# A change to a kernel

A Trainium2 kernel in raw Bass. Each change is traced through the code before it is run; then its result is given, and at the end why.

## The inputs

From the reference program:

~~~python
kernel_name = 'mk_seq_preln_d4_jaxref_r8_a78c78'
~~~

The reference program's inputs, by name, type and shape:

~~~text
L0_attn_x: float32 [16, 256, 128]
L0_attn_Wq: float32 [128, 1024]
L0_attn_Wk: float32 [128, 1024]
L0_attn_Wv: float32 [128, 1024]
L0_attn_Wg: float32 [128, 1024]
L0_attn_Wo: float32 [1024, 128]
L0_attn_w1: float32 [128, 342]
L0_attn_w2: float32 [128, 342]
L0_attn_w3: float32 [342, 128]
L0_attn_g_attn: float32 [128]
L0_attn_g_ffn: float32 [128]
L0_ffn_weight: float32 [128, 128]
L0_ffn_bias: float32 [128]
L1_attn_Wq: float32 [128, 128]
L1_attn_bq: float32 [128]
L1_attn_Wk: float32 [128, 128]
L1_attn_bk: float32 [128]
L1_attn_Wv: float32 [128, 128]
L1_attn_bv: float32 [128]
L1_attn_Wo: float32 [128, 128]
L1_attn_bo: float32 [128]
L1_ffn_wg: float32 [128, 8]
L1_ffn_w1: float32 [8, 128, 512]
L1_ffn_b1: float32 [8, 512]
L1_ffn_w2: float32 [8, 512, 128]
L1_ffn_b2: float32 [8, 128]
L2_attn_Wq: float32 [128, 128]
L2_attn_Wk: float32 [128, 128]
L2_attn_Wv: float32 [128, 128]
L2_attn_Wo: float32 [128, 128]
L2_ffn_ln1_g: float32 [128]
L2_ffn_ln1_b: float32 [128]
L2_ffn_w1: float32 [512, 128]
L2_ffn_b1: float32 [512]
L2_ffn_ln2_g: float32 [512]
L2_ffn_ln2_b: float32 [512]
L2_ffn_w2: float32 [128, 512]
L2_ffn_b2: float32 [128]
L3_attn_ln_gamma: float32 [128]
L3_attn_ln_beta: float32 [128]
L3_attn_W_in: float32 [128, 512]
L3_attn_b_in: float32 [512]
L3_attn_conv_w: float32 [4, 256]
L3_attn_conv_b: float32 [256]
L3_attn_W_x: float32 [256, 96]
L3_attn_W_dt: float32 [64, 256]
L3_attn_b_dt: float32 [256]
L3_attn_A_log: float32 [256, 16]
L3_attn_D: float32 [256]
L3_attn_W_out: float32 [256, 128]
L3_attn_b_out: float32 [128]
L3_ffn_router_w: float32 [128, 8]
L3_ffn_router_b: float32 [8]
L3_ffn_w1: float32 [8, 128, 512]
L3_ffn_b1: float32 [8, 512]
L3_ffn_w2: float32 [8, 512, 128]
L3_ffn_b2: float32 [8, 128]
L3_ffn_ln_g: float32 [128]
L3_ffn_ln_b: float32 [128]
~~~

## The kernel

This version passes the check below. Parts that the changes do not touch are left out, as marked.

~~~python
from contextlib import ExitStack
import concourse.bass as bass
import numpy as np
from concourse import mybir
F32 = mybir.dt.float32
BF16 = mybir.dt.bfloat16
I32 = mybir.dt.int32
U32 = mybir.dt.uint32
ALU = mybir.AluOpType
ACT = mybir.ActivationFunctionType
AXX = mybir.AxisListType.X
ds = bass.ds
P = 128
SEQ = 256
NSEQ = 16
NTILE = NSEQ * SEQ // P
# ... lines 17 to 21 left out
def wait_apart(eng, g, sem, value):
# ... lines 23 to 25 left out
    if eng is g.pool:
        eng.tensor_tensor(scrap, g.ones[:, 0:1], g.ones[:, 0:1], ALU.mult)
# ... lines 28 to 52 left out
def constants():
    c = {}
    t = np.arange(P)
# ... lines 56 to 58 left out
    same = (t // blk) == (u // blk)
    mid = np.where(same & (loc_t >= half) & (loc_u >= half) & (u <= t), 1.0, 0.0)
    mid -= np.where(same & (loc_t < half) & (loc_u < half) & (u > t), 1.0, 0.0)
    upto = np.where(u <= t, 1.0, 0.0)
    def from_to(a, b):
        return np.where((t.T >= a) & (t.T < b), 1.0, 0.0).reshape(P, 1)
    both = [from_to(half, blk), from_to(blk, blk + half)]
    first = both + [from_to(half, P), from_to(blk + half, P)]
    second = both + [from_to(0, half), from_to(0, blk + half)]
    c["gate_sums"] = np.stack([np.concatenate([mid] + ends, 1) for ends in (first, second)], 1)
# ... lines 69 to 74 stand in the diff
    spare = np.zeros((E_N * CAP1, ROW), np.int32)
    spare[:, P] = RESULTS + np.arange(E_N * CAP1)
    c["spare_rows"] = spare.view(np.float32)
    c["expert_order"] = np.broadcast_to(8.0 - np.arange(8), (P, 8))
    freq = np.exp(np.arange(0, 8, 2, dtype=np.float32) * np.float32(-np.log(10000.0) / 8))
    ang = (np.arange(SEQ, dtype=np.float32)[:, None] * freq).T
    rope = np.zeros((HD, RH, SEQ), np.float32)
    rope[0::2], rope[1::2] = np.cos(ang)[:, None, :], -np.sin(ang)[:, None, :]
    c["rope"] = rope.reshape(P, SEQ)
    c["max_rows"] = np.where((u % 64 < 24) & (u % 8 == np.arange(8)), 1.0, 0.0)
    r = u - DR
    c["part_sum"] = np.where((r >= 0) & (r < 3 * NS) & (r % NS == np.arange(NS)), 1.0, 0.0)
    c["part_signs"] = np.concatenate([np.where((r >= n * NS) & (r < 3 * NS), -1.0, 0.0) for n in (1, 2)], 1)
    own = np.where(t <= u, 0.0, -3e38)
    c["causal"] = np.concatenate([own, np.zeros((P, P)), own], 1)
    return {k: np.ascontiguousarray(v if v.dtype == np.int32 else v.astype(np.float32)) for k, v in c.items()}
# ... lines 91 to 94 left out
def load(nc, g):
    g.loaded = nc.alloc_semaphore("loaded")
    sig = Signals(nc, "load")
    sb = Space(nc, "load")
# ... lines 99 to 102 left out
    with nc.Block() as block:
# ... lines 104 to 108 left out
        def _(pool):
            pool.memset(g.ident[:, :], 0.0).then_inc(made, 1)
            pool.memset(g.neg_half[:, :], -0.5)
            pool.memset(g.ones[:, :], 1.0)
            pool.memset(g.zeros[:, :], 0.0)
            pool.wait_ge(made, 1)
            pool.affine_select(out=g.ident[:, :], in_=g.ident[:, :], compare_op=ALU.not_equal, fill=1.0,
# ... lines 116 to 126 left out
class Norm:
    def __init__(self, g, sb, sig, eps2=None):
# ... lines 129 to 134 left out
    def vector(self, dve):
# ... lines 136 to 139 left out
        if self.eps2 is None:
# ... lines 141 to 149 left out
    def gpsimd(self, pool):
# ... lines 151 to 153 left out
        if self.eps2 is not None:
# ... lines 155 to 162 left out
    def __init__(self, g, sb, sig, n=2):
# ... lines 164 to 179 left out
def gla(nc, g):
    sb, sig = Space(nc, "gla"), Signals(nc, "gla")
    pb = g.pb
    QK, PREP, EX, SC, OB = (pb[0], pb[2]), (pb[1], pb[7]), pb[3], pb[4:6], pb[6]
    R = range(2)
# ... lines 185 to 234 left out
        before = ORDER[i]
# ... lines 236 to 242 left out
    def pe_item(pe, s, k, item):
# ... lines 244 to 250 left out
        if kind == "h":
            pe.wait_ge(hn_ready, s + 1)
            for t in range(2):
                ins = pe.transpose(PB[:, t * P:(t + 1) * P], hn[:, t, :], g.ident[:, :])
# ... lines 255 to 279 left out
    def act_item(act, s, k, item):
# ... lines 281 to 290 left out
        if kind == "k" or kind == "q":
            psum, done, summed = (k_psum, ksq_ready, kss_ready) if kind == "k" else (q_psum, qsq_ready, qss_ready)
# ... lines 293 to 297 left out
            act.activation(sq[:, :], PB[:, :], ACT.Square).then_inc(done, 1)
# ... lines 299 to 304 left out
    def dve_item(dve, s, k, item):
# ... lines 306 to 315 left out
        if kind == "k" or kind == "q":
            done, summed = (ksq_ready, kss_ready) if kind == "k" else (qsq_ready, qss_ready)
            dve.wait_ge(done, s * 4 + (c + 1))
            dve.tensor_reduce(ss[:, int(kind == "k"), c // 2, (c % 2) * 8:(c % 2 + 1) * 8],
                              sq[:, :].rearrange("p (h d) -> p h d", d=DK), AXX, ALU.add).then_inc(summed, 1)
        if kind == "v":
# ... lines 322 to 324 left out
            dve.tensor_tensor(chunk_out(vs[k], c).rearrange("p (h d) -> p h d", d=DK),
                              PB[:, :].rearrange("p (h d) -> p h d", d=DK),
                              rnk[:, c // 2, (c % 2) * 8:(c % 2 + 1) * 8].unsqueeze(2).broadcast_to([P, 8, DK]),
# ... lines 328 to 404 left out
    def dve_factors(dve, s, hp):
# ... lines 406 to 409 left out
        def factor(t, col, n):
            return e[:, t, P + col:P + col + n].unsqueeze(2).broadcast_to([P, n, 64])
        def of_tiles(col):
            return e[:, :, P + col:P + col + 1].broadcast_to([P, 2, 64])
# ... lines 414 to 422 left out
    def dve_seen(dve, s, hp):
        b = hp % 2
        wait_apart(dve, g, s_psum, at(s, hp))
        for hd in range(2):
            dve.copy_predicated(sT[b][:, hd, 0:2 * P], g.seen[:, :], SC[hd][:, 0:2 * P]).then_inc(sc_ready, 1)
# ... lines 428 to 432 left out
    def turns(eng, start, body, end):
        for step in range(HP):
            start(eng, step)
        body(eng, 0, 0, 1)
        with eng.Fori(0, NSEQ // 2 - 1) as i:
# ... lines 438 to 475 left out
    with nc.Block() as block:
# ... lines 477 to 482 left out
        def _(dve):
# ... lines 484 to 486 left out
            dve.tensor_copy(identb[:, :], g.ident[:, :])
            dve.tensor_tensor(heads[:, :], g.ident[:, 0:16], g.ident[:, 16:32], ALU.add).then_inc(headed, 1)
            dve.wait_ge(headed, 1)
            dve.tensor_tensor(heads[:, :], heads[:, :], g.ident[:, 32:48], ALU.add).then_inc(headed, 1)
            dve.wait_ge(headed, 2)
            dve.tensor_copy(sel[:, :, :], heads[:, :].unsqueeze(2).broadcast_to([P, HEADS, DK]))
            for b in R:
                for t in (sT[b],):
                    flat = t[tuple([slice(None)] * len(t.shape))]
                    ins = dve.memset(flat, 0.0)
# ... lines 497 to 504 left out
        def _(pool):
# ... lines 506 to 512 left out
            def scales(s):
                for j, out, summed, bounded, done in ((1, rnk[:, :, :], kss_ready, kmax_ready, rnk_ready),
# ... lines 515 to 518 left out
                    pool.tensor_tensor(out, ss[:, j, :, :], halves(g.neg_half[:, 0:2 * HEADS]), ALU.pow)\
                        .then_inc(done, 1)
# ... lines 521 to 531 left out
            nothing = halves(g.zeros[:, 0:2 * HEADS])
            with pool.Fori(0, NSEQ // 2) as i:
# ... lines 534 to 551 left out
def swiglu(nc, g):
    sb, sig = Space(nc, "ffn"), Signals(nc, "ffn")
# ... lines 554 to 574 left out
    with nc.Block() as block:
# ... lines 576 to 581 left out
        def _(dve):
# ... lines 583 to 633 left out
            with dve.Fori(0, NSEQ // 2 - 1) as i:
# ... lines 635 to 640 left out
        def _(pool):
            with pool.Fori(0, NSEQ // 2) as i:
# ... lines 643 to 647 left out
        def _(act):
# ... lines 649 to 666 left out
            with act.Fori(0, NSEQ // 2 - 1) as i:
# ... lines 668 to 670 left out
        def _(pe):
            pe.wait_ge(prep, 2)
            def tokens(i):
                for u in U:
# ... lines 675 to 677 left out
                    for h in range(2):
                        ins = pe.transpose(T[u][:, h * P:(h + 1) * P], hn[u][:, h, :], g.ident[:, :])
# ... lines 680 to 702 left out
            with pe.Fori(1, NSEQ // 2 - 1) as i:
# ... lines 704 to 713 left out
    def step(self, f, apart=None):
        for u in self.items:
            if self.n:
                if apart:
                    wait_apart(self.eng, apart, self.sems[u], self.i * self.per + self.n)
                else:
                    self.eng.wait_ge(self.sems[u], self.i * self.per + self.n)
            f(u).then_inc(self.sems[u], 1)
        self.n += 1
# ... lines 723 to 726 left out
        ins = dve.tensor_scalar(out[:, h, :], g.x[:, ds(s * (2 * P) + h * P, P)], mean_of(g, s * 2 + h),
                                scale_of(scale, s * 2 + h), ALU.subtract, ALU.mult)
    return ins
MX_STEPS = 12
def mx_quantise(chain, x, y, amax, sc, z, r, t, n):
# ... lines 732 to 735 left out
    def wide(ap):
        return ap.unsqueeze(2).broadcast_to([P, n, 32])
    chain.step(lambda u: dve.tensor_reduce(amax[u][:, :], blocks(x[u]), AXX, ALU.max, apply_absolute_value=True))
    chain.step(lambda u: dve.tensor_scalar(sc[u][:, :], amax[u][:, :], float(np.float32(1 / 7.5)) / 8, 1e-30 / 8,
# ... lines 740 to 754 left out
    def ties(u):
        for k in range(3):
            ins = dve.tensor_scalar(t[u][:, k, 0:w], z[u][:, k, 0:w], 0.5 * 2 ** k, float(2 ** k), ALU.is_ge, ALU.mult)
# ... lines 758 to 764 left out
def mx_linear(nc, g):
    sb, sig = Space(nc, "mx"), Signals(nc, "mx")
# ... lines 767 to 783 left out
    with nc.Block() as block:
        @block.vector
        def _(dve):
# ... lines 787 to 793 left out
            flat = [xn[u][:, :, :].rearrange("p a b -> p (a b)") for u in U]
            def quantised(i):
# ... lines 796 to 800 left out
                mx_quantise(ch, flat, y, amax, sc, z, r, t, 8)()
# ... lines 802 to 811 left out
            with dve.Fori(0, NSEQ // 2 - 1) as i:
# ... lines 813 to 819 left out
        def _(act):
            with act.Fori(0, NSEQ // 2) as i:
# ... lines 822 to 825 left out
        def _(pe):
            pe.wait_ge(wq_steps, MX_STEPS + 2)
            pe.transpose(T[0][:, 0:P], g.mx_w[:, :], g.ident[:, :]).then_inc(wT_psum, 1)
            pe.wait_ge(wT_ready, 1)
            def product(i):
                for u in U:
                    pe.wait_ge(steps[u], i * (MX_STEPS + 3) + MX_STEPS + 3)
                    for h in range(2):
                        ins = pe.transpose(T[u][:, h * P:(h + 1) * P], xn[u][:, h, :], g.ident[:, :])
                    ins.then_inc(xT_psum[u], 1)
                for u in U:
# ... lines 837 to 839 left out
                    for h in range(2):
                        o = O[u][:, h * P:(h + 1) * P]
                        pe.matmul(o, xT[u][:, h * P:(h + 1) * P], wT[:, :], start=True, stop=False)
                        ins = pe.matmul(o, g.ones[0:1, :], g.mx_b[:, :], start=False, stop=True)
                    ins.then_inc(o_psum[u], 1)
            product(0)
            with pe.Fori(1, NSEQ // 2) as i:
# ... lines 847 to 849 left out
def causal_attention(nc, g):
    sb, sig = Space(nc, "ca"), Signals(nc, "ca")
# ... lines 852 to 854 left out
    QS = float(P) ** -0.5
# ... lines 856 to 874 left out
    with nc.Block() as block:
        @block.vector
        def _(dve):
# ... lines 878 to 884 left out
            def attended(i, more=True):
# ... lines 886 to 892 left out
                for u in U:
                    dve.wait_ge(sm_ready[u], i + 1)
                    dve.tensor_reduce(mx[u][:, 0:1], sm[u][:, 0:P], AXX, ALU.max)
                    dve.tensor_reduce(mx[u][:, 1:2], sm[u][:, P:3 * P], AXX, ALU.max).then_inc(mx_ready[u], 1)
# ... lines 897 to 923 left out
            with dve.Fori(0, NSEQ // 2 - 1) as i:
# ... lines 925 to 930 left out
        def _(act):
# ... lines 932 to 936 left out
            def attended(i, more=True):
# ... lines 938 to 942 left out
                for u in U:
                    act.wait_ge(nmx_ready[u], i + 1)
                    act.activation(sm[u][:, 0:P], sm[u][:, 0:P], ACT.Exp, bias=mx[u][:, 0:1],
                                   accum_out=sums[u][:, 0:1])
                    act.activation(sm[u][:, P:3 * P], sm[u][:, P:3 * P], ACT.Exp, bias=mx[u][:, 1:2],
                                   accum_out=sums[u][:, 1:2]).then_inc(p_ready[u], 1)
# ... lines 949 to 954 left out
            with act.Fori(0, NSEQ // 2 - 1) as i:
# ... lines 956 to 958 left out
        def _(pe):
            def tokens(i):
                for u in U:
                    pe.wait_ge(xn_ready[u], i + 1)
                    for h in range(2):
                        ins = pe.transpose(B[u][3][:, h * P:(h + 1) * P], xn[u][:, h, :], g.ident[:, :])
                    ins.then_inc(xT_psum[u], 1)
            def attended(i, more=True):
                for u in U:
# ... lines 968 to 973 left out
                    for h in range(2):
                        o = B[u][2][:, h * P:(h + 1) * P]
                        pe.matmul(o, xT[u][:, h * P:(h + 1) * P], g.l1_Wv[:, :], start=True, stop=False)
                        ins = pe.matmul(o, g.ones[0:1, :], g.l1_bv[:, :], start=False, stop=True)
# ... lines 978 to 983 left out
                for u in U:
                    pe.wait_ge(p_ready[u], i + 1)
                    for j in range(3):
                        ins = pe.transpose(B[u][0][:, j * P:(j + 1) * P], sm[u][:, j * P:(j + 1) * P], g.ident[:, :])
# ... lines 988 to 1005 left out
            with pe.Fori(1, NSEQ // 2 - 1) as i:
                attended(i)
            attended(NSEQ // 2 - 1, False)
    sb.close()
    sig.close()
E_N, HID = 8, 512
HC = HID // P
GT = 4
NGROUP = NTILE // GT
TOKENS = NTILE * P
CAP1 = 2 * ((TOKENS + E_N - 1) // E_N)
# ... lines 1017 to 1022 stand in the diff
    norm = Norm(g, sb, sig)
    xn = [sb(f"xn{u}", [P, 2, P]) for u in U]
    xT = [sb(f"xT{u}", [P, SEQ]) for u in U]
    rows = [g.xT[:, :], sb("rows", [P, NTILE * ROW])[:, :]]
    lg = sb("lg", [P, NTILE * E_N])
    xn_ready, xT_psum, xT_ready, kept0, kept1, lg_psum, lg_ready = (
        sig("xn", 2), sig("xTp", 2), sig("xT", 2), sig("kept0", 2), sig("kept1", 2), sig("lgp", 2), sig("lg", 2))
    T = [g.pb[2 * u] for u in U]
    L = [g.pb[2 * u + 1] for u in U]
    a3 = [sb(f"a{k}", [P, NTILE, E_N]) for k in range(8)]
    b2 = [sb(f"b{k}", [P, NTILE]) for k in range(6)]
    total = sb("total", [P, 3, NTILE * E_N])
    done, exp_ready, oh_ready, cum_psum, cum_ready = sig("done"), sig("exp"), sig("oh"), sig("cump"), sig("cum")
# ... lines 1036 to 1051 stand in the diff
        return ap[:, :].unsqueeze(2).broadcast_to([P, NTILE, E_N])
    def per_expert(ap):
        return ap.unsqueeze(1).broadcast_to([P, NTILE, E_N])
    def row_ids(k):
        return rows[k].rearrange("p (t c) -> p t c", c=ROW)[:, :, P].bitcast(I32)
    with nc.Block() as block:
        @block.vector
        def _(dve):
            norm.vector(dve)
            for k in range(2):
                dve.tensor_copy(row_ids(k), g.ids[:, k, :])
            def logits(i):
# ... lines 1064 to 1068 left out
                for u in U:
                    dve.wait_ge(lg_psum[u], i + 1)
                    dve.tensor_copy(lg[:, ds(i * (4 * E_N) + u * 2 * E_N, 2 * E_N)], L[u][:, 0:2 * E_N])\
                        .then_inc(lg_ready[u], 1)
            logits(0)
            with dve.Fori(1, NSEQ // 2) as i:
                logits(i)
            n = [0]
            def step(ins):
                n[0] += 1
                ins.then_inc(done, 1)
                dve.wait_ge(done, n[0])
            for u in U:
                dve.wait_ge(lg_ready[u], NSEQ // 2)
            lg3 = lg[:, :].rearrange("p (t e) -> p t e", e=E_N)
            pr, oh1, oh2, tmp, val, hit, over, even = a3
            m, s1, p1, p2, w1, w2 = b2
            step(dve.tensor_reduce(m[:, :], lg3, AXX, ALU.max))
            step(dve.tensor_tensor(pr[:, :, :], lg3, per_tile(m), ALU.subtract))
            dve.tensor_scalar(base[:, :], g.expert_order[:, :], -float(cap), 8.0 * cap - 1.0, ALU.mult, ALU.add)
            dve.tensor_scalar(spare[:, :, :], g.ids[:, :, :], float(E_N * cap), None, ALU.add)
            dve.wait_ge(exp_ready, 1)
            step(dve.tensor_reduce(s1[:, :], pr[:, :, :], AXX, ALU.add))
            step(dve.reciprocal(s1[:, :], s1[:, :]))
            step(dve.tensor_tensor(pr[:, :, :], pr[:, :, :], per_tile(s1), ALU.mult))
            for oh, top in ((oh1, p1), (oh2, p2)):
                step(dve.tensor_reduce(top[:, :], pr[:, :, :], AXX, ALU.max))
                step(dve.tensor_tensor(tmp[:, :, :], pr[:, :, :], per_tile(top), ALU.is_equal))
                step(dve.tensor_tensor(tmp[:, :, :], tmp[:, :, :], per_expert(g.expert_order[:, :]), ALU.mult))
                step(dve.tensor_reduce(m[:, :], tmp[:, :, :], AXX, ALU.max))
                step(dve.tensor_tensor(oh[:, :, :], tmp[:, :, :], per_tile(m), ALU.is_equal))
                if oh is oh1:
                    step(dve.scalar_tensor_tensor(out=pr[:, :, :], in0=oh[:, :, :], scalar=-2.0, in1=pr[:, :, :],
                                                  op0=ALU.mult, op1=ALU.add))
            step(dve.tensor_tensor(m[:, :], p1[:, :], p2[:, :], ALU.add))
            step(dve.reciprocal(m[:, :], m[:, :]))
            step(dve.tensor_tensor(w1[:, :], p1[:, :], m[:, :], ALU.mult))
            step(dve.tensor_tensor(w2[:, :], p2[:, :], m[:, :], ALU.mult))
# ... lines 1107 to 1140 stand in the diff
            else:
                dve.tensor_copy(hit[:, :, :], oh1[:, :, :]).then_inc(oh_ready, 1)
            def queued(k, oh, wk, chosen, place):
                step(dve.tensor_tensor(chosen, chosen, oh[:, :, :], ALU.mult))
                step(dve.tensor_tensor(place, place, per_expert(base[:, :]), ALU.add))
                step(dve.tensor_tensor(place, place, chosen, ALU.mult))
                step(dve.tensor_reduce(ok[:, :], chosen, AXX, ALU.add))
                step(dve.tensor_reduce(m[:, :], place, AXX, ALU.add))
                step(dve.tensor_tensor(g.gate[:, k, :], wk[:, :], ok[:, :], ALU.mult))
                step(dve.tensor_scalar(ok[:, :], ok[:, :], -1.0, 1.0, ALU.mult, ALU.add))
# ... lines 1151 to 1153 left out
            for k in range(2):
                dve.wait_ge(cum_psum, k + 1)
                step(dve.tensor_copy(total[:, 0, :], tot_bank[:, 0:256]))
                step(dve.tensor_copy(total[:, 2, :], cum_bank[:, 0:256]))
                tv = total[:, :, :].rearrange("p k (t e) -> p k t e", e=E_N)
                for e in range(E_N):
                    ins = dve.tensor_tensor_scan(tv[:, 1, :, e], tv[:, 0, :, e], g.zeros[:, 0:NTILE], 0.0,
                                                 ALU.add, ALU.add)
                step(ins)
                step(dve.tensor_copy(small[1 + k][:, :], tv[:, 1, NTILE - 1, :]))
                step(dve.tensor_tensor(total[:, 1, :], total[:, 1, :], total[:, 0, :], ALU.subtract))
                place = total[:, 2, :].rearrange("p (t e) -> p t e", e=E_N)
                step(dve.tensor_tensor(total[:, 2, :], total[:, 2, :], total[:, 1, :], ALU.add))
                if k:
                    step(dve.tensor_tensor(place, place, per_expert(small[1][:, :]), ALU.add))
                if not by_weight:
                    step(dve.tensor_scalar(tmp[:, :, :], place, cap + 0.5, None, ALU.is_le))
                    queued(k, (oh1, oh2)[k], (w1, w2)[k], tmp[:, :, :], place)
                elif k == 0:
                    step(dve.tensor_tensor(place2[:, :], total[:, 2, :], flat(over), ALU.mult))
                else:
                    step(dve.tensor_scalar(tmp[:, :, :], place, cap + 0.5, None, ALU.is_le))
                    step(dve.tensor_tensor(tmp[:, :, :], tmp[:, :, :], even[:, :, :], ALU.mult))
                    step(dve.tensor_tensor(place, place, tmp[:, :, :], ALU.mult))
                    step(dve.tensor_tensor(place2[:, :], place2[:, :], total[:, 2, :], ALU.add))
                    step(dve.tensor_tensor(over[:, :, :], over[:, :, :], tmp[:, :, :], ALU.add))
                    for j in range(2):
                        step(dve.tensor_copy(tmp[:, :, :], over[:, :, :]))
                        step(dve.tensor_copy(total[:, 2, :], place2[:, :]))
                        queued(j, (oh1, oh2)[j], (w1, w2)[j], tmp[:, :, :], place)
                dve.tensor_copy(small[3][:, :], small[1][:, :]).then_inc(cum_ready, 1)
        @block.gpsimd
        def _(pool):
            norm.gpsimd(pool)
            with pool.Fori(0, NSEQ // 2) as i:
# ... lines 1189 to 1204 left out
        def _(act):
            with act.Fori(0, NSEQ // 2) as i:
# ... lines 1207 to 1215 left out
            act.wait_ge(done, 2)
            act.activation(flat(a3[0]), flat(a3[0]), ACT.Exp).then_inc(exp_ready, 1)
        @block.tensor
        def _(pe):
            with pe.Fori(0, NSEQ // 2) as i:
                for u in U:
                    pe.wait_ge(xn_ready[u], i + 1)
                    for h in range(2):
                        ins = pe.transpose(T[u][:, h * P:(h + 1) * P], xn[u][:, h, :], g.ident[:, :])
                    ins.then_inc(xT_psum[u], 1)
                for u in U:
                    pe.wait_ge(xT_ready[u], i + 1)
                    for h in range(2):
                        o = L[u][:, h * E_N:(h + 1) * E_N]
                        ins = pe.matmul(o, xT[u][:, h * P:(h + 1) * P], w[:, :], start=True, stop=bias is None)
                        if bias is not None:
# ... lines 1232 to 1241 stand in the diff
                    pe.wait_ge(cum_ready, 1)
                oh = flat((a3[6], a3[7])[k] if by_weight else (a3[1], a3[2])[k])
                pe.matmul(cum_bank[:, 0:256], g.upto[:, :], oh, start=True, stop=True)
                pe.matmul(tot_bank[:, 0:256], g.ones[:, :], oh, start=True, stop=True).then_inc(cum_psum, 1)
    sb.close()
    sig.close()
def experts(nc, g, name, w1, b1, w2, b2, last, cap, queue, results):
    sb, sig = Space(nc, name), Signals(nc, name)
    TILES = cap // P
    HT = TILES // 2
    W = HT * P
    N = 2 * E_N
# ... lines 1254 to 1270 left out
    with nc.Block() as block:
        @block.sync
        def _(sp):
            for e in range(E_N):
# ... lines 1275 to 1291 left out
        def _(pool):
# ... lines 1293 to 1302 left out
            with pool.Fori(0, NGROUP) as i:
# ... lines 1304 to 1315 left out
        def _(pe):
            def turned(u):
# ... lines 1318 to 1321 left out
                for t in range(HT):
                    ins = pe.transpose(T[u % 2][:, t * P:(t + 1) * P], x[e % XR][:, half * HT + t, 0:P], g.ident[:, :])
# ... lines 1324 to 1341 left out
            turned(0)
            for u in range(N + 1):
                if u + 1 < N:
                    turned(u + 1)
# ... lines 1346 to 1350 left out
        def _(dve):
            def turned(u):
# ... lines 1353 to 1356 left out
            def result(u):
# ... lines 1358 to 1360 left out
                dve.tensor_tensor(y[u % YR][:, :, :], Y[u % 2][:, 0:W].rearrange("p (t d) -> p t d", d=P),
                                  b2[:, u // 2, :].unsqueeze(1).broadcast_to([P, HT, P]), ALU.add).then_inc(y_ready, 1)
            turned(0)
            for u in range(N + 1):
                if u + 1 < N:
                    turned(u + 1)
                if u:
                    result(u - 1)
            flat = acc[:, :, :].rearrange("p t d -> p (t d)")
            for i in range(NGROUP):
# ... lines 1371 to 1400 left out
                if last:
# ... lines 1402 to 1408 left out
                    dve.tensor_tensor(acc[:, :, :], acc[:, :, :],
                                      g.l3_ln_g[:, :].unsqueeze(1).broadcast_to([P, GT, P]), ALU.mult)\
                        .then_inc(ln_ready, 1)
                    dve.wait_ge(ln_ready, i * 4 + 2)
                    dve.tensor_tensor(acc[:, :, :], acc[:, :, :],
                                      g.l3_ln_b[:, :].unsqueeze(1).broadcast_to([P, GT, P]), ALU.add)\
                        .then_inc(ln_ready, 1)
                    dve.wait_ge(ln_ready, i * 4 + 3)
                    dve.tensor_tensor(g.x[:, cols], flat, g.x[:, cols], ALU.add).then_inc(ln_ready, 1)
# ... lines 1418 to 1424 left out
def router3(nc, g):
    router(nc, g, "r3", g.r3_w, g.r3_b, True, CAP3, g.queue3)
def experts3(nc, g):
    experts(nc, g, "e3", g.e3_w1, g.e3_b1, g.e3_w2, g.e3_b2, True, CAP3, g.queue3, g.results3)
# ... lines 1429 to 1438 left out
        step = places[1] - places[0] if len(places) > 1 else 1
# ... lines 1440 to 1445 left out
def rope_attention(nc, g):
    sb, sig = Space(nc, "ra"), Signals(nc, "ra")
    norm = Norm(g, sb, sig)
    fin = Finish(g, sb, sig, 1)
    SC = float(HD) ** -0.5
    R = range(3)
# ... lines 1452 to 1481 left out
    def pe_tokens(pe, n):
# ... lines 1483 to 1485 left out
        for h in range(2):
            ins = pe.transpose(PR[0][:, h * P:(h + 1) * P], xn[:, h, :], g.ident[:, :])
# ... lines 1488 to 1515 left out
    def pe_scores(pe, s, k, p, a):
# ... lines 1517 to 1521 left out
        for t in range(2):
            out = SB[a][:, t * 256:(t + 1) * 256]
            pe.matmul(out, kk[k][rows, p, t * P:(t + 1) * P], qz[k][rows, p, :], start=True, stop=False)
            ins = pe.matmul(out, max_of[every, p:p + 1].broadcast_to([64, P]), neg[k][every, :],
# ... lines 1526 to 1537 left out
    def pe_heads(pe, s):
        pe.wait_ge(cs0_ready, s + 1)
        pe.wait_ge(cs1_ready, s + 1)
        for t in range(2):
            for a in range(4):
                ins = pe.transpose(PR[t][:, a * P:(a + 1) * P], cs[:, a, t * P:(t + 1) * P], g.ident[:, :])
        ins.then_inc(ct_psum, 1)
    def pe_normalised(pe, s):
        pe.wait_ge(cn_ready, s + 1)
        for t in range(2):
            ins = pe.transpose(PR[0][:, t * P:(t + 1) * P], cn[:, t, :], g.ident[:, :])
# ... lines 1549 to 1567 left out
        for step in range(RP):
# ... lines 1569 to 1606 left out
    def dve_rotate(dve, n):
# ... lines 1608 to 1610 left out
        dve.tensor_tensor(halves(qk[:, :]), halves(PR[1][:, :]),
                          g.rope[:, :].unsqueeze(1).broadcast_to([P, 2, SEQ]), ALU.mult).then_inc(rope_ready, 1)
    def dve_maxima(dve, n, p):
        for a in range(2):
            dve.wait_ge(m_psum, n * RH + (2 * p + a + 1))
            dve.tensor_reduce(mx[:, :, a, p], halves(MX[a]), AXX, ALU.max).then_inc(mx_ready, 1)
# ... lines 1617 to 1629 left out
    def dve_divided(dve, s):
# ... lines 1631 to 1636 left out
        for t in range(2):
            ins = dve.tensor_tensor(cn[:, t, :].rearrange("p (h d) -> p h d", h=RH), views[t][:, :, 0:HD],
                                    rinv[:, t, :].unsqueeze(2).broadcast_to([P, RH, HD]), ALU.mult)
# ... lines 1640 to 1655 left out
        for step in range(RP):
# ... lines 1657 to 1704 left out
        for step in range(RP):
# ... lines 1706 to 1722 left out
    def turns(eng, start, body, end):
        start(eng)
        body(eng, 0, 0, True, True)
        with eng.Fori(0, (NSEQ - 4) // 3) as i:
# ... lines 1727 to 1731 left out
    with nc.Block() as block:
        @block.sync
        def _(sp):
            def spread(n, k):
                D = g.rope_rows[k]
                ready = (hi_ready, mid_ready, low_ready)
                for part, side, (at, many, step) in WRITES:
                    sp.wait_ge(ready[part], n + 1)
                    rows = D[side, at:at + (many - 1) * step + 1:step].rearrange("j r c -> r j c")
                    sp.dma_start(rows, parts[part][:, side * 256:(side + 1) * 256].unsqueeze(1)
                                 .broadcast_to([P, many, 256])).then_inc(written, 16)
# ... lines 1743 to 1745 left out
                for side, to in ((1, kk[k]), (0, qz[k])):
                    rows = D[side].rearrange("j (r a p) c -> a (j r) p c", a=2, p=RP)
                    for a in range(2):
                        sp.dma_start(to[64 * a:64 * a + KR, :, :], rows[a]).then_inc(copied, 16)
# ... lines 1750 to 1756 left out
        def _(dve):
# ... lines 1758 to 1761 left out
            dve.tensor_copy(identb[:, :], g.ident[:, :]).then_inc(zeroed, 1)
# ... lines 1763 to 1766 left out
        def _(pool):
# ... lines 1768 to 1780 left out
            with pool.Fori(1, NSEQ) as n:
# ... lines 1782 to 1792 left out
def ternary_mlp(nc, g):
    sb, sig = Space(nc, "tm"), Signals(nc, "tm")
# ... lines 1795 to 1801 left out
    unit = sb("unit", [P, 2])
# ... lines 1803 to 1822 left out
    with nc.Block() as block:
        @block.vector
        def _(dve):
            norm.vector(dve)
            n = [0]
            def step(ins):
                n[0] += 1
                ins.then_inc(prep, 1)
                dve.wait_ge(prep, n[0])
# ... lines 1832 to 1848 left out
            dve.tensor_copy(scale[:, :], unit[:, :]).then_inc(w_ready, 1)
# ... lines 1850 to 1927 left out
        def _(pe):
            pe.wait_ge(prep, 1)
            pe.matmul(g.pb[7][:, 0:2], g.ones[:, :], part[:, :], start=True, stop=True).then_inc(sum_psum, 1)
# ... lines 1931 to 1937 left out
            pe.matmul(g.pb[5][:, 0:P], g.ones[0:1, :], g.l2_b2[:, :], start=False, stop=True).then_inc(fold_psum, 1)
            pe.wait_ge(prep, 16)
            def tokens(i):
                for u in U:
                    pe.wait_ge(xn_ready[u], i + 1)
                    for h in range(2):
                        ins = pe.transpose(B[u][0][:, h * P:(h + 1) * P], xn[u][:, h, :], g.ident[:, :])
                    ins.then_inc(xT_psum[u], 1)
            def mlp(i, more=True):
# ... lines 1947 to 1962 left out
                for u in U:
                    pe.wait_ge(a2_ready[u], i + 1)
                    for h in range(2):
                        ins = pe.matmul(B[u][3][:, h * 256 + W2:h * 256 + W2 + 1], a2s[u][:, h * P:(h + 1) * P],
                                        g.ones[:, 0:1], start=True, stop=True)
# ... lines 1968 to 1970 left out
            with pe.Fori(1, NSEQ // 2 - 1) as i:
# ... lines 1972 to 1977 left out
def mamba(nc, g):
    sb, sig = Space(nc, "mb"), Signals(nc, "mb")
    st, mv = sb("st", [P, 2, 6]), sb("mv", [P, 4])
    R = range(2)
# ... lines 1982 to 2149 left out
    def pe_prepare(pe, s, k, stage):
        if stage == 0:
# ... lines 2152 to 2154 left out
            for h in range(2):
                ins = pe.transpose(TB[:, h * P:(h + 1) * P], xn[:, h, :], g.ident[:, :])
# ... lines 2157 to 2161 left out
        if stage in (1, 2):
# ... lines 2163 to 2166 left out
            ins = pe.matmul(UB[:, c * 256:c * 256 + 3], g.ident[:, :], edge[:, c, 0:3], start=False, stop=True)
# ... lines 2168 to 2185 left out
        if stage == 7:
            pe.wait_ge(rest_ready, s + 1)
            for h in range(2):
                ins = pe.transpose(TB[:, h * P:(h + 1) * P], xd[:, h * P:(h + 1) * P], g.ident[:, :])
            ins.then_inc(bT_psum, 1)
        if stage == 6:
            pe.wait_ge(du_ready, s + 1)
            pe.wait_ge(bT_ready, s + 1)
            for h in range(2):
                for c in range(ND):
                    ins = pe.transpose(TB[:, h * DI + c * P:h * DI + (c + 1) * P], z[:, c, h * P:(h + 1) * P],
                                       g.ident[:, :])
# ... lines 2198 to 2206 left out
    def dve_read(dve, s, grp):
# ... lines 2208 to 2211 left out
        dve.tensor_tensor(hc[grp % 2][:, :, :, :], hs[grp % 2][:, :, :, :],
                          RC[grp % 2][:, :].rearrange("p (n t) -> p n t", n=2).unsqueeze(2)
                          .broadcast_to([P, 2, ND, SEQ]), ALU.mult).then_inc(hc_ready, 1)
# ... lines 2215 to 2259 left out
    def pe_inputs(pe, s, n):
# ... lines 2261 to 2263 left out
        for c in range(ND):
            for h in range(2):
                ins = pe.transpose(DB[n % 2][:, c * 256 + h * P:c * 256 + (h + 1) * P],
                                   w[n % RH][:, h, c * P:(c + 1) * P], g.ident[:, :])
        ins.then_inc(dbu_psum, 1)
    def pe_broadcast(pe, s, k, grp):
        if grp == 0:
            pe.wait_ge(bc_ready, s + 1)
        for j in range(2):
            col = 2 * grp + j
            ins = pe.matmul(RC[grp % 2][:, j * 256:(j + 1) * 256], sel[:, col:col + 1].broadcast_to([P, P]),
                            bc[k][:, :], start=True, stop=True)
        ins.then_inc(bc_psum, 1)
    def pe_sum(pe, s, grp):
# ... lines 2278 to 2280 left out
        for j in range(2):
            n = 2 * grp + j
            ins = pe.matmul(YB[:, :], g.ident[:, :], hc[grp % 2][:, j, :, :].rearrange("p c t -> p (c t)"),
                            start=(n == 0), stop=(n == NS - 1))
        ins.then_inc(y_psum, 1)
    def pe_out(pe, s, k):
# ... lines 2287 to 2289 left out
        for h in range(2):
# ... lines 2291 to 2293 left out
            ins = pe.matmul(o, g.ones[0:1, :], g.b_out[:, :], start=False, stop=True)
# ... lines 2295 to 2300 left out
    def turns(start, body, end):
        def run(eng):
            start(eng)
            body(eng, 0, 0, 1)
            with eng.Fori(0, NSEQ // 2 - 1) as i:
# ... lines 2306 to 2314 left out
    def dve_body(dve, s, k, nxt):
        for n in range(NS):
# ... lines 2317 to 2323 left out
            if n == GATE and nxt is not None:
# ... lines 2325 to 2334 left out
            if nxt is not None and n in DVE_WHEN:
# ... lines 2336 to 2353 left out
    def act_body(act, s, k, nxt):
        for n in range(NS):
            if n == 0 and nxt is not None:
# ... lines 2357 to 2359 left out
            elif nxt is not None:
# ... lines 2361 to 2363 left out
            if nxt is not None and n in ACT_WHEN:
                for stage in ACT_WHEN[n]:
                    act_prepare(act, nxt, 1 - k, stage)
            if nxt is None and n == 4:
# ... lines 2368 to 2378 left out
    def pe_body(pe, s, k, nxt):
        for n in range(NS):
            if n + 2 < NS:
                pe_inputs(pe, s, n + 2)
            elif nxt is not None:
# ... lines 2384 to 2387 left out
            if n % 2 == 0 and n:
# ... lines 2389 to 2391 left out
                elif nxt is not None:
# ... lines 2393 to 2395 left out
            if nxt is not None and n in PE_WHEN:
# ... lines 2397 to 2477 left out
    sig = Signals(nc, "store")
# ... lines 2479 to 2488 left out
def program(nc, ins, consts, out):
    g = Globals()
    ctx = ExitStack()
    with ctx:
        def sb(name, shape, dt=F32):
            return ctx.enter_context(nc.sbuf_tensor(name, shape, dt))
# ... lines 2495 to 2499 left out
        g.ident, g.neg_half, g.ones = sb("ident", [P, P]), sb("neg_half", [P, NTILE]), sb("ones", [P, P])
        g.scrap, g.waits, g.pool = sb("scrap", [P, 64]), 0, nc.gpsimd
        g.zeros, g.xT, g.gate = sb("zeros", [P, NTILE]), sb("rows_or_y", [P, NTILE * ROW]), sb("gate", [P, 2, NTILE])
        def dram(name, rows, cols):
            return nc.dram_tensor(name, (rows, cols), F32, kind="Internal").ap()
        g.queue1, g.queue3 = dram("queue1", E_N * CAP1 + RESULTS, ROW), dram("queue3", E_N * CAP3 + RESULTS, ROW)
        g.results1, g.results3 = dram("results1", RESULTS + E_N * CAP1, P), dram("results3", RESULTS + E_N * CAP3, P)
# ... lines 2507 to 2511 left out
            g.loads.append((t[tuple([slice(None)] * len(shape))], src))
            return t
        def whole(t):
            return t[tuple([slice(None)] * len(t.shape))]
        def column(name, v):
            n = v.shape[0]
            return weight(name, v.rearrange("(p k) -> p k", k=1), [n, 1])
        def row(name, v):
            return weight(name, v.rearrange("(a n) -> a n", a=1), [1, v.shape[0]])
# ... lines 2521 to 2526 stand in the diff
        g.Wq = weight("Wq", ins["L0_attn_Wq"], [P, HEADS * DK])
        g.Wk = weight("Wk", ins["L0_attn_Wk"], [P, HEADS * DK])
        g.Wv = weight("Wv", ins["L0_attn_Wv"], [P, HEADS * DK])
        g.Wg = weight("Wg", ins["L0_attn_Wg"], [P, HEADS * DK])
        g.Wo = weight("Wo", ins["L0_attn_Wo"].rearrange("(c p) n -> p c n", p=P), [P, HP, P])
        g.w1 = weight("w1", ins["L0_attn_w1"], [P, DFF])
        g.w2 = weight("w2", ins["L0_attn_w2"], [P, DFF])
        g.w3 = weight("w3", ins["L0_attn_w3"].rearrange("(c p) n -> p c n", p=FW), [FW, FC, P])
        g.g_attn = column("g_attn", ins["L0_attn_g_attn"])
        g.g_ffn = column("g_ffn", ins["L0_attn_g_ffn"])
        g.ids = const("ids")
# ... lines 2538 to 2544 left out
        def spread(name, v):
            return weight(name, v.rearrange("(a n) -> a n", a=1).broadcast_to([P, v.shape[0]]), [P, v.shape[0]])
        g.l1_bo = spread("l1_bo", ins["L1_attn_bo"])
        def expert_weights(name, w1, b1, w2, b2):
            return (weight(name + "_w1", w1.rearrange("e p h -> p e h"), [P, E_N, HID]),
                    weight(name + "_b1", b1, [P, E_N, HC]),
                    weight(name + "_w2", w2.rearrange("e (c p) d -> p e c d", p=P), [P, E_N, HC, P]),
                    weight(name + "_b2", b2.rearrange("(a e) d -> a e d", a=1).broadcast_to([P, E_N, P]), [P, E_N, P]))
        g.r1_w = weight("r1_w", ins["L1_ffn_wg"], [P, E_N])
        g.e1_w1, g.e1_b1, g.e1_w2, g.e1_b2 = expert_weights("e1", *(ins["L1_ffn_" + n] for n in ("w1", "b1", "w2", "b2")))
        g.moe_loads, g.loads = g.loads[-4:], g.loads[:-4]
        g.r3_w, g.r3_b = weight("r3_w", ins["L3_ffn_router_w"], [P, E_N]), row("r3_b", ins["L3_ffn_router_b"])
        g.e3_w1, g.e3_b1, g.e3_w2, g.e3_b2 = g.e1_w1, g.e1_b1, g.e1_w2, g.e1_b2
        g.expert_loads = [(whole(g.e3_w1), ins["L3_ffn_w1"].rearrange("e p h -> p e h")),
                          (whole(g.e3_b1), ins["L3_ffn_b1"]),
                          (whole(g.e3_w2), ins["L3_ffn_w2"].rearrange("e (c p) d -> p e c d", p=P)),
                          (whole(g.e3_b2), ins["L3_ffn_b2"].rearrange("(a e) d -> a e d", a=1)
                           .broadcast_to([P, E_N, P]))]
# ... lines 2563 to 2584 left out
        for to, rows in ((g.queue1, E_N * CAP1), (g.queue3, E_N * CAP3)):
            g.loads.append(tuple(a[0:rows, :].rearrange("(p j) c -> p (j c)", p=P) for a in (to, consts["spare_rows"])))
        for to in (g.results1, g.results3):
            g.loads.append((to[0:RESULTS, :].rearrange("(j p) c -> p j c", p=P),
                            consts["empty"].unsqueeze(1).broadcast_to([P, RESULTS // P, P])))
# ... lines 2590 to 2592 left out
def laid_out(inputs):
    a = {k: np.asarray(v) for k, v in inputs.items()}
    def down(v):
        return v.reshape(-1, P).T
    for n in ("L1_ffn_b1", "L3_ffn_b1"):
        a[n] = a[n].reshape(E_N, HC, P).transpose(2, 0, 1)
    for n in ("L2_attn_Wq", "L2_attn_Wk", "L2_attn_Wv", "L2_attn_Wo"):
        a[n] = a[n].T
    for n in ("L2_attn_Wq", "L2_attn_Wk"):
        a[n] = np.repeat(a[n].reshape(P, P // 2, 2)[:, :, 0], 2, axis=1)[:, rope_order()]
# ... lines 2603 to 2610 left out
def kernel(**inputs):
# ... lines 2612 to 2614 left out
    arrays, ins, consts = {}, {}, {}
    for name, a in laid_out(inputs).items():
        a = np.ascontiguousarray(a)
        arrays[f"in_{name}"] = a
        ins[name] = nc.dram_tensor(f"in_{name}", a.shape, mybir.dt.from_np(a.dtype), kind="ExternalInput").ap()
# ... lines 2620 to 2626 left out
~~~

## The check

Each version is built for the chip and then run in the instruction-level simulator with its race detector on. The run must end, and the outputs must be finite and agree with the reference within bounds. A version can fail by a data race, a semaphore race, a deadlock, NaN or inf, wrong values, a read of memory that it has not written, or a refusal by the build. The simulator fills memory that was never written with NaN and refuses most reads of bytes that still belong to an earlier tile.

## Change 1, to the kernel above

~~~diff
--- before.py
+++ after.py
@@ -69,6 +69,7 @@
     seen = (t >= u).astype(np.int32)
     c["seen"] = np.concatenate([seen, seen], 1).astype(np.int32)
     c["upto"] = upto
+    c["same_expert"] = np.where(t % E_N == u % E_N, 1.0, 0.0)
     ids = np.arange(RESULTS).reshape(2, NTILE, P).transpose(2, 0, 1)
     c["ids"] = ids
     c["empty"] = np.zeros((P, P))
@@ -1017,6 +1018,7 @@
 CAP3 = int(TOKENS * 1.5 / E_N)
 ROW = P + 1
 RESULTS = 2 * TOKENS
+CANDS = 3
 def router(nc, g, name, w, bias, by_weight, cap, queue):
     sb, sig = Space(nc, name), Signals(nc, name)
     U = range(2)
@@ -1036,16 +1038,18 @@
     hit_ready, cnt_psum = sig("hit"), sig("cntp")
     slots_ready, sent = sig("slots"), nc.alloc_semaphore(f"{name}_sent")
     small = [sb(f"s{k}", [P, E_N]) for k in range(4)]
-    bit, prefix, cand, keep = [sb(f"i{k}", [P, E_N], I32) for k in range(4)]
-    worth = sb("worth", [P, E_N])
-    hits, ones = sb("hits", [P, E_N], BF16), sb("ones", [P, P], BF16)
+    unit, cand, keep = sb("unit", [P, CANDS], I32), sb("cand", [P, CANDS], I32), sb("keep", [P, CANDS])
+    prefix, gain = sb("prefix", [P, 1], I32), sb("gain", [P, 1], I32)
+    worth, counts = sb("worth", [P, CANDS]), sb("counts", [P, CANDS])
+    by_expert, seen, limit = sb("by_expert", [P, 2 * P]), sb("seen", [P, 2 * P]), sb("limit", [P, E_N])
+    val_ready, turned_psum, found, limit_psum = sig("val"), sig("turned"), sig("found"), sig("limitp")
     base = sb("base", [P, E_N])
     place2 = sb("place2", [P, NTILE * E_N])
     ok, spare = sb("ok", [P, NTILE]), sb("spare", [P, 2, NTILE])
     slot = [sb(f"slot{k}", [P, NTILE], U32) for k in range(2)]
     cum_bank, tot_bank, cnt_bank = g.pb[4], g.pb[5], g.pb[6]
-    BITS = 30
-    PER_BIT = 6
+    STEPS = 15
+    PER_STEP = 6
     def flat(ap):
         return ap[:, :, :].rearrange("p t e -> p (t e)")
     def per_tile(ap):
@@ -1107,34 +1111,40 @@
             if by_weight:
                 step(dve.tensor_tensor(val[:, :, :], oh1[:, :, :], per_tile(w1), ALU.mult))
                 step(dve.tensor_tensor(tmp[:, :, :], oh2[:, :, :], per_tile(w2), ALU.mult))
-                step(dve.tensor_tensor(val[:, :, :], val[:, :, :], tmp[:, :, :], ALU.add))
-                step(dve.memset(prefix[:, :], 0))
-                step(dve.memset(bit[:, :], 1 << (BITS - 1)))
-                step(dve.memset(worth[:, :], float(1 << BITS)))
-                step(dve.tensor_copy(ones[:, :], g.ones[:, :]))
+                dve.tensor_tensor(val[:, :, :], val[:, :, :], tmp[:, :, :], ALU.add).then_inc(val_ready, 1)
+                dve.memset(prefix[:, :], 0)
+                for j in range(CANDS):
+                    dve.memset(unit[:, j:j + 1], (j + 1) << (2 * STEPS - 2))
+                step(dve.memset(worth[:, :], float(1 << (2 * STEPS - 2))))
+                dve.wait_ge(turned_psum, 1)
+                step(dve.tensor_copy(by_expert[:, :], cnt_bank[:, 0:2 * P]))
                 so_far = n[0]
-                with dve.Fori(0, BITS) as b:
+                with dve.Fori(0, STEPS) as b:
                     def after(k):
-                        dve.wait_ge(done, b * PER_BIT + (so_far + k))
-                    dve.tensor_tensor(cand[:, :], prefix[:, :], bit[:, :], ALU.bitwise_or).then_inc(done, 1)
+                        dve.wait_ge(done, b * PER_STEP + (so_far + k))
+                    dve.tensor_tensor(cand[:, :], prefix[:, 0:1].broadcast_to([P, CANDS]), unit[:, :],
+                                      ALU.bitwise_or).then_inc(done, 1)
                     after(1)
-                    dve.tensor_tensor(hit[:, :, :], val[:, :, :], per_expert(cand[:, :].bitcast(F32)), ALU.is_ge)\
-                        .then_inc(done, 1)
-                    after(2)
-                    with nc.allow_low_precision(reason="counts up to 32 are exact in bf16"):
-                        dve.tensor_reduce(hits[:, :], hit[:, :, :].rearrange("p t e -> p e t"), AXX, ALU.add)\
-                            .then_inc(hit_ready, 1)
-                    dve.tensor_scalar(bit[:, :], bit[:, :], 1, None, ALU.logical_shift_right).then_inc(done, 1)
-                    dve.tensor_scalar(worth[:, :], worth[:, :], 0.5, None, ALU.mult).then_inc(done, 1)
-                    after(4)
+                    for j in range(CANDS):
+                        ins = dve.tensor_scalar(seen[:, :], by_expert[:, :], cand[:, j:j + 1].bitcast(F32), 0.0,
+                                                ALU.is_ge, ALU.add, accum_out=counts[:, j:j + 1])
+                    ins.then_inc(hit_ready, 1)
+                    dve.tensor_scalar(unit[:, :], unit[:, :], 2, None, ALU.logical_shift_right).then_inc(done, 1)
                     dve.wait_ge(cnt_psum, b + 1)
-                    dve.scalar_tensor_tensor(out=keep[:, :], in0=cnt_bank[:, 0:E_N], scalar=CAP3 - 0.5,
+                    dve.scalar_tensor_tensor(out=keep[:, :], in0=tot_bank[:, 0:CANDS], scalar=CAP3 - 0.5,
                                              in1=worth[:, :], op0=ALU.is_ge, op1=ALU.mult).then_inc(done, 1)
+                    after(3)
+                    dve.tensor_scalar(worth[:, :], worth[:, :], 0.25, None, ALU.mult).then_inc(done, 1)
+                    with nc.allow_low_precision(reason="up to three times a power of two is exact"):
+                        dve.tensor_reduce(gain[:, :], keep[:, :], AXX, ALU.add).then_inc(done, 1)
                     after(5)
-                    dve.tensor_tensor(prefix[:, :], prefix[:, :], keep[:, :], ALU.bitwise_or).then_inc(done, 1)
+                    dve.tensor_tensor(prefix[:, :], prefix[:, :], gain[:, :], ALU.bitwise_or).then_inc(done, 1)
                     after(6)
-                n[0] = so_far + BITS * PER_BIT
-                thr = per_expert(prefix[:, :].bitcast(F32))
+                n[0] = so_far + STEPS * PER_STEP
+                dve.tensor_copy(small[0][:, 0:1], g.zeros[:, 0:1]).then_inc(found, 1)
+                dve.wait_ge(limit_psum, 1)
+                step(dve.tensor_copy(limit[:, :], cnt_bank[:, 0:E_N]))
+                thr = per_expert(limit[:, :])
                 step(dve.tensor_tensor(over[:, :, :], val[:, :, :], thr, ALU.is_gt))
                 dve.tensor_tensor(even[:, :, :], val[:, :, :], thr, ALU.is_equal).then_inc(oh_ready, 1)
                 dve.wait_ge(oh_ready, 1)
@@ -1232,10 +1242,18 @@
                             ins = pe.matmul(o, g.ones[0:1, :], bias[:, :], start=False, stop=True)
                     ins.then_inc(lg_psum[u], 1)
             if by_weight:
-                with pe.Fori(0, BITS) as b:
+                pe.wait_ge(val_ready, 1)
+                for h in range(2):
+                    ins = pe.transpose(cnt_bank[:, h * P:(h + 1) * P], flat(a3[4])[:, h * P:(h + 1) * P],
+                                       g.ident[:, :])
+                ins.then_inc(turned_psum, 1)
+                with pe.Fori(0, STEPS) as b:
                     pe.wait_ge(hit_ready, b + 1)
-                    pe.matmul(cnt_bank[:, 0:E_N], ones[:, :], hits[:, :], start=True, stop=True)\
+                    pe.matmul(tot_bank[:, 0:CANDS], g.same_expert[:, :], counts[:, :], start=True, stop=True)\
                         .then_inc(cnt_psum, 1)
+                pe.wait_ge(found, 1)
+                pe.transpose(cnt_bank[:, 0:P], prefix[:, 0:1].bitcast(F32).broadcast_to([P, P]), g.ident[:, :])\
+                    .then_inc(limit_psum, 1)
             pe.wait_ge(oh_ready, 1)
             for k in range(2):
                 if k:
@@ -2521,6 +2539,7 @@
         def const(name, dt=F32):
             return weight("c_" + name, consts[name], list(consts[name].shape), dt)
         g.gate_sums, g.seen = const("gate_sums"), const("seen", I32)
+        g.same_expert = const("same_expert")
         g.causal, g.upto, g.expert_order = const("causal"), const("upto"), const("expert_order")
         g.part_sum, g.part_signs = const("part_sum"), const("part_signs")
         g.rope, g.max_rows = const("rope"), const("max_rows")
~~~

### Trace

1. The hunks, in order.
 - `constants()`: adds `same_expert`, [128,128] float.
 - Router header: `CANDS = 3`.
 - Allocations: `bit`, `hits`, `ones` and the [P,8] forms of `prefix`, `cand`, `keep`, `worth` go. `unit`, `cand`, `keep`, `worth`, `counts` [P,3], `prefix`, `gain` [P,1], `by_expert`, `seen` [P,256], `limit` [P,8] and semaphores `val_ready`, `turned_psum`, `found`, `limit_psum` come. `BITS = 30`, `PER_BIT` become `STEPS = 15`, `PER_STEP = 6`.
 - VectorE: the search runs on a transposed copy, three candidates a trip, reading `tot_bank` (pb[5]); transposes pass through `cnt_bank` (pb[6]).
 - TensorE: two transposes, 15 matmuls, one final transpose.
 - `program`: loads `g.same_expert`.

2. Constant. `E_N` is a module name defined later, but `constants()` already uses it for `spare`, at call time. The matrix is symmetric in `t` and `u`, so the orientation set in lines left out does not matter, and it has the same broadcast shape as `upto`. `const("same_expert")` appends to `g.loads` before `g.moe_loads, g.loads = g.loads[-4:], ...`, whose last four are still the expert weights. The loader's own lines are left out; the load is registered through the same `weight` path as `upto`.

3. Layout. `a3[4]` is `val` in `pr, oh1, oh2, tmp, val, ...`. `flat` gives column t*8+e, 256 columns. Transpose h puts `val[p, h*128+r]` at `cnt_bank[r, h*128+p]`. Row r therefore belongs to expert r%8, for both halves, since 128 is a multiple of 8. Each row holds 256 values, and 16 rows an expert give 4096 = TOKENS. The matmul yields at partition m the sum over rows with r%8 == m%8, so every partition gets the full count of its own expert. The counts are integers of at most 256 a row and 4096 in total, in fp32 operands.

4. Arithmetic. First trip: `unit` = 1, 2, 3 times 2^28; the largest, 805306368, fits int32 and has few significant bits. `worth` = 2^28, used before its first scaling. Was the old start one power higher? It was 2^30 halved before use at 2^29; now the scaling comes after `keep`, so 2^28 is right for a two-bit digit. Trip 7: units are (j+1)*2^14 and worth is 2^28/4^7 = 2^14. Last trip, 14: units 1, 2, 3 and worth 1. `unit` is shifted raw by 2.
 Candidates rise with j and are positive floats, so counts fall and the passing flags are a prefix of the three. The sum of `keep` is 0 to 3 times worth, exactly the digit. `gain` is exact on conversion to int32, and the OR touches unused bits only. The prefix stays below 2^30, so no candidate is a NaN or infinity pattern. Every candidate is above zero, as before, so unchosen tokens are not counted.

5. Is the accumulation right? `ALU.is_ge, ALU.add` with second scalar 0.0 leaves the 0/1 flag, and the accumulation adds. If the second op also names the reduction, it is still addition with a zero seed. The three outputs go to separate columns of `counts`. The scalar is a [P,1] fp32 view of `cand`, the other an immediate; both are allowed.

6. Count of `done` in a trip: `cand` 1, `unit` 2, `keep` 3, `worth` 4, `gain` 5, `prefix` 6. `after(1)` guards the pointer-scalar read that the Trainium skill's VectorE page warns is stale without a wait. `after(3)` precedes both the rewrite of `worth` and the read of `keep`; `after(5)` precedes the read of `gain`; `after(6)` closes the trip. Base so_far: trip 0 waits so_far+1 to +6, trip 14 waits up to so_far+90, and `n[0]` becomes so_far+90. This agrees.

7. Setup ordering. `prefix` and `unit` memsets carry no increment, but `step(dve.memset(worth...))` follows them. The PSUM page calls VectorE's queue strict FIFO, and the increment attached to an engine instruction fires on completion; the waited last memset therefore covers the earlier ones. `by_expert` has its own step.

8. Handshake with TensorE. The last of three counting instructions increments `hit_ready`; TensorE waits b+1, reads `counts`, writes `tot_bank`, increments `cnt_psum`. VectorE waits b+1 before `keep`. Can trip b+1 overwrite `counts` while matmul b reads? No: VectorE passed `cnt_psum >= b+1`. Can matmul b+1 write pb[5] while `keep` of trip b reads? No: its `hit_ready` comes after `after(6)`. `unit` shifts while the matmul runs, touching neither operand.

9. `seen` is written three times in succession with no wait. Is that a race? Nobody reads `seen`; all three writes have one shape and one address on a strict FIFO engine, so the last write lands last. Those instructions also read `by_expert` and `cand`, which none of them writes. The skill's measured same-engine hazard is read after write; it does not state how the detector treats such repeated writes. Some doubt remains on this one, and its bytes cannot affect a value.

10. Banks. The two first transposes wait `val_ready`, attached to the final add into `val`, and the earlier write of `tmp` was stepped. `turned_psum` is on the second, and TensorE matmuls complete in order, so the copy is covered. The transposes never accumulate into one another and use disjoint columns. pb[6] is next written after `found`, which follows the `by_expert` copy. `limit` is copied and waited before `oh_ready`; later uses of pb[5] wait on `oh_ready`, after the last `keep`.

11. Final transpose. The input is `prefix` bitcast to fp32 with a zero step in the free dimension, [128,128]; a zero-step stationary operand also appears as `sel[...].broadcast_to([P, P])`. Output[i,j] = prefix[j], so columns 0 to 7 carry experts 0 to 7 on every partition. `found` rides on a copy after the loop's last `after(6)`, so `prefix` has landed. It writes `small[0]`, while the printed later code uses `small[1]`, `[2]`, `[3]`. Input and output are both fp32, keeping the bits needed by `is_equal`.

12. Builder matters. `gain` is an int32 reduction output and sits under `allow_low_precision`. `keep` reads one PSUM input and one SBUF input. `ops` on `prefix`, `gain`, `unit` are all int32. The scope of old `ones`, `hits`, `bit` ends with the rewritten block in the printed lines. Per partition the router grows by about 1.7 KiB and the globals by 512 bytes; the total cannot be formed from what is printed. Four more semaphores per router are allocated for router1 too and stay unused there.

13. Router1, with `by_weight` false, skips both branches; `hit` is still written in its `else` path, and `oh_ready` counts are unchanged.

14. No fault follows from the printed lines. The riskiest new access is the `counts`/`tot_bank` exchange, closed by `dve.wait_ge(cnt_psum, b + 1)` together with `after(6)`. The residual doubts are the repeated `seen` writes and the unseen space total. The forecast is a pass.

Verdict before the run: it passes the check (chance of passing: 86 in 100).

### Result

The version failed with a data race.

~~~text
RaceCondition: Single-core race (core 0)
WRITE(r3_seen) without proper synchronization with prior op WRITE(r3_seen) which is DVE instruction #5072, but this WRITE is only synchronized with DVE instructions through #5071.
Prior Instruction I-13885 : DVE TensorScalarPtr wait:S[r3_done]>=R[DVE_tmp_13882] out=[dt.float32@r3_seen_set:[[256, 128], [1, 256]], dt.float32@r3_counts_set:[[3, 128], [1, 1]]] in=[dt.float32@r3_by_expert_set:[[256, 128], [1, 256]], dt.float32@r3_cand_set:[[3, 128], [1, 1]], 0] op0=AluOpType.is_ge reverse0=False op1=AluOpType.add reverse1=False apply_transpose=False is_tensor_scalar_addr=False is_scalar_tensor_tensor=False is_tensor_tensor_scan=False negate_second_output=False 
Current Instruction I-13886 : DVE TensorScalarPtr out=[dt.float32@r3_seen_set:[[256, 128], [1, 256]], dt.float32@r3_counts_set+1:[[3, 128], [1, 1]]] in=[dt.float32@r3_by_expert_set:[[256, 128], [1, 256]], dt.float32@r3_cand_set+1:[[3, 128], [1, 1]], 0] op0=AluOpType.is_ge reverse0=False op1=AluOpType.add reverse1=False apply_transpose=False is_tensor_scalar_addr=False is_scalar_tensor_tensor=False is_tensor_tensor_scan=False negate_second_output=False 
~~~

## Trying a fix

Step 9 noticed these repeated writes but relied on queue order. In the message, I-13885 (j = 0, DVE #5072) writes all 256 columns of `r3_seen` and column 0 of `counts`; I-13886 (j = 1) writes the same `r3_seen` bytes and column 1, while synchronized only through #5071. The change's `for j in range(CANDS):` issues three such writes with no wait between them; only the last increments `hit_ready`. A repair needs three disjoint scratch outputs, or a wait or an explicit drain between each write and the next. Disjoint outputs leave `PER_STEP` alone. `hit`, `over` and `even` each hold 256 columns; the printed weighted path writes `over` and `even` only after the search and does not use `hit`. Across trips, `hit_ready` and `cnt_psum` order each reuse. The other printed loop, the `unit` memsets, writes separate columns.

~~~diff
--- before.py
+++ after.py
@@ -1042,5 +1042,5 @@
     prefix, gain = sb("prefix", [P, 1], I32), sb("gain", [P, 1], I32)
     worth, counts = sb("worth", [P, CANDS]), sb("counts", [P, CANDS])
-    by_expert, seen, limit = sb("by_expert", [P, 2 * P]), sb("seen", [P, 2 * P]), sb("limit", [P, E_N])
+    by_expert, limit = sb("by_expert", [P, 2 * P]), sb("limit", [P, E_N])
     val_ready, turned_psum, found, limit_psum = sig("val"), sig("turned"), sig("found"), sig("limitp")
     base = sb("base", [P, E_N])
@@ -1127,5 +1127,5 @@
                     after(1)
                     for j in range(CANDS):
-                        ins = dve.tensor_scalar(seen[:, :], by_expert[:, :], cand[:, j:j + 1].bitcast(F32), 0.0,
+                        ins = dve.tensor_scalar(flat((hit, over, even)[j]), by_expert[:, :], cand[:, j:j + 1].bitcast(F32), 0.0,
                                                 ALU.is_ge, ALU.add, accum_out=counts[:, j:j + 1])
                     ins.then_inc(hit_ready, 1)
~~~

Each of the three instructions now writes its own tensor and its own `counts` column, so no unsynchronized overlap remains among them. Reuse in the next trip follows `cnt_psum`, and `over` and `even` get their real values after the stepped copy to `limit`. Semaphore counts stay the same and the space total falls by 1 KiB per partition. The remaining risk is a left-out use of `hit`, or a second fault hidden in the later search or final transpose. Chance of passing: 88 in 100.

The patched version passed the check.

The pass confirms that disjoint outputs remove the race, and no second fault shows; the patched version was not run on a chip. The patch cures the fault without an added wait. It keeps the three-candidate search and gives up only the dedicated `seen`: `hit`, `over` and `even` now serve as scratch until the search ends. That no left-out line needs them then is borne out by the run. No other printed place needs mending.

## Why change 1 failed

The rule comes from the message: a second VectorE write to the same bytes needs a wait or an explicit drain that covers the first, and VectorE's queue order does not count. A wait on a later VectorE compute instruction covers the first write too. Before the change, each trip wrote `hit` once and `after(2)` waited on that write before the reduction read it.

On a chip, no printed line reads the router's `seen`; the results used are in `counts`, in separate columns. Whichever write lands last, no value changes, so only the checker objects (not run on a chip).

The trace in hindsight. The forecast was wrong at step 9. It found the exact lines, "`seen` is written three times in succession with no wait", then let them pass with some doubt. Its argument supports the values, but the check also fails a version for a data race, whether or not a value changes. The step assumed that in-order issue satisfies the detector for a write after a write.

The printed code pointed the other way. `step` waits on `done` after the instruction it wraps, even on one engine, and within a trip `after(k)` orders the dependent instructions. The VectorE page's warning is about a read after a write, so step 9 could not rest the repeated writes on it, and the doubt should have carried the verdict. Step 14 repeats the error: it says that no fault follows from the printed lines and calls the `counts`/`tot_bank` exchange the riskiest access, although that exchange is ordered and the writes of `seen` are not.

The recounts in steps 3, 4, 6 and 8 hold, as does the 1.7 KiB growth in step 12. The patched version passed with those parts unchanged, apart from the 1 KiB that dropping `seen` gives back.

To carry over. When a loop adds VectorE instructions with an accumulator output, check their elementwise output too. Any bytes that VectorE writes again with no wait or explicit drain covering the first write are a data race to this checker, in a loop or not, even if VectorE alone writes them and nobody reads them.
